# A change to a kernel

A Trainium2 kernel in Tile for eight cores. Each change is traced through the code before it is run; then its result is given, and at the end why.

## The inputs

From the reference program:

~~~python
kernel_name = 'mk_prb_d1_jaxref_r4_402321'
~~~

The reference program's inputs, by name, type and shape, before any split over the cores:

~~~text
L0_attn_x: bfloat16 [2, 4096, 256]
L0_attn_W_el: bfloat16 [256, 24]
L0_attn_b_el: bfloat16 [24]
L0_attn_W_le: bfloat16 [24, 256]
L0_attn_b_le: bfloat16 [256]
L0_ffn_w1: bfloat16 [256, 1024]
L0_ffn_b1: bfloat16 [1024]
L0_ffn_w2: bfloat16 [1024, 256]
L0_ffn_b2: bfloat16 [256]
~~~

## The kernel

This version passes the check below.

~~~python
import math
import ml_dtypes
import numpy as np
import concourse.bass as bass
import concourse.tile as tile
from concourse import mybir
from concourse.libnrt import (
    PhysicalAddress,
    get_dma_mask_from_physical,
    logical_to_physical_core_id,
)
N_CORES = 8
D_MODEL = 256
D_HID = 1024
N_TOK = 8192
TOK = N_TOK // N_CORES
P = 128
NT = TOK // P
NQ = 4
TQ = NT // NQ
NG = NT // 4
QTOK = TQ * P
NB = 24
HB = D_HID // P
CW = D_MODEL + NB
N_WARM = 10
PE = mybir.EngineType.PE
ACT = mybir.EngineType.Activation
DVE = mybir.EngineType.DVE
BF = mybir.dt.bfloat16
F32 = mybir.dt.float32
ALU = mybir.AluOpType
ACTF = mybir.ActivationFunctionType
AX = mybir.AxisListType
POOL = mybir.EngineType.Pool
SP = mybir.EngineType.SP
GOLAY_A = np.array(
    [
        [1, 1, 1, 0, 1, 1, 1, 0, 0, 0, 1, 1],
        [1, 1, 0, 1, 1, 1, 0, 0, 0, 1, 1, 0],
        [1, 0, 1, 1, 1, 0, 0, 0, 1, 1, 0, 1],
        [0, 1, 1, 1, 0, 0, 0, 1, 1, 0, 1, 1],
        [0, 0, 0, 0, 1, 1, 1, 1, 1, 1, 1, 1],
        [1, 1, 1, 1, 0, 0, 0, 0, 0, 0, 0, 0],
        [0, 0, 0, 0, 1, 1, 1, 1, 0, 0, 0, 0],
        [1, 1, 0, 0, 1, 1, 0, 0, 1, 1, 0, 0],
        [1, 0, 1, 0, 1, 0, 1, 0, 1, 0, 1, 0],
        [0, 1, 0, 1, 0, 1, 0, 1, 0, 1, 0, 1],
        [1, 0, 0, 1, 1, 0, 0, 1, 1, 0, 0, 1],
        [0, 1, 1, 0, 0, 1, 1, 0, 0, 1, 1, 0],
    ],
    dtype=np.float32,
)
def input_shard_spec():
    return {}
def _bf16_consts():
    n = np.arange(D_MODEL)
    ang = 2.0 * np.pi * np.outer(n, n) / D_MODEL
    hart = (np.cos(ang) + np.sin(ang)) / 16.0
    hart = hart.reshape(2, P, D_MODEL).transpose(1, 0, 2)
    return np.ascontiguousarray(hart).astype(ml_dtypes.bfloat16)
def _small_consts():
    hmat = np.concatenate([GOLAY_A.T, np.eye(12, dtype=np.float32)], axis=1)
    chk = np.zeros((P, 48), np.float32)
    for t in range(4):
        chk[32 * t : 32 * t + NB, 12 * t : 12 * t + 12] = hmat.T
    packed = np.ascontiguousarray(np.concatenate([np.eye(P), chk], axis=1).astype(ml_dtypes.bfloat16))
    packed = packed.view(np.float32)
    p = np.arange(P)
    e = p[:, None] * 8 + np.arange(8)[None, :]
    sc = np.array([2.0, 4.0, 8.0, 16.0, 32.0])
    inside = e[:, None, :] < (sc * sc)[None, :, None]
    limit = np.where(inside, 0.0, -3.0e38)
    lx = np.log(sc)
    den = 5.0 * np.sum(lx * lx) - np.sum(lx) ** 2
    coef = -(5.0 * lx - np.sum(lx)) / den
    val = e + 1.0
    table = coef[None, :, None] * np.log(val)[:, None, :]
    k = np.stack([p, p + P], axis=1)
    ka = np.abs(np.where(k < 128, k, k - 256)) / 256.0 + 1e-08
    base = np.concatenate([np.pi - ka, np.pi / 2 + ka], axis=1)
    slope = np.concatenate([-1.0 - 0.5 * ka, -1.0 - 0.1 * ka * ka], axis=1)
    quad = np.full((P, 4), -0.2)
    parts = [limit.reshape(P, 40), val, table.reshape(P, 40), base, slope, quad]
    return np.concatenate([packed] + [a.astype(np.float32) for a in parts], axis=1)
def kernel(tc: tile.TileContext, ins: dict, outs: list) -> None:
    nc = tc.nc
    out = outs[0]
    x = ins["L0_attn_x"][:, :, :].rearrange("b s d -> (b s) d")
    hart_d = nc.inline_tensor(_bf16_consts(), name="hart_c")
    cf_np = _small_consts()
    cf_d = nc.inline_tensor(cf_np, name="cf")
    CF = cf_np.shape[1]
    with (
        tc.sbuf_pool(name="sb", bufs=1) as sb,
        tc.psum_pool(name="ps_t", bufs=1) as ps_t,
        tc.psum_pool(name="ps_h", bufs=4) as ps_h,
        tc.psum_pool(name="ps_o", bufs=2) as ps_o,
        tc.psum_pool(name="ps_m", bufs=1) as ps_m,
    ):
        xs = sb.tile([P, 8], BF, name="xs")
        cf = sb.tile([P, CF], F32, name="cf_s")
        xt = [sb.tile([P, n, D_MODEL], BF, name=f"x{i}") for i, n in enumerate((1, 1, TQ, NT - 2 * TQ))]
        def xtile(t):
            return xt[t][:, 0, :] if t < 2 else xt[2][:, t - 2, :] if t < 4 else xt[3][:, t - 4, :]
        def xtiles(a, b):
            return xt[2][:, a - 2 : b - 2, :] if a < 4 else xt[3][:, a - 4 : b - 4, :]
        w1 = [sb.tile([P, 2, D_HID // 2], BF, name=f"w1{i}") for i in range(2)]
        w2 = sb.tile([P, HB, D_MODEL], BF, name="w2")
        hx = sb.tile([P, 2, D_MODEL], BF, name="hx")
        wel = sb.tile([P, 2, NB], BF, name="wel")
        b1r = sb.tile([HB, P], BF, name="b1r")
        belb = sb.tile([P, NB], BF, name="belb")
        w4b = sb.tile([P, D_MODEL], BF, name="w4b")
        w4 = sb.tile([P, D_MODEL], BF, name="w4")
        w1v = ins["L0_ffn_w1"][:, :].rearrange("(c p) h -> p c h", p=P)
        nc.scalar.dma_start(out=xs[:], in_=x[0:4, :].rearrange("r (p e) -> (r p) e", e=8))
        hh = D_HID // 2
        for arm in tc.SwitchCoreId([SP], n=256):
            rank = arm.logical % N_CORES
            xm = x[rank * TOK : (rank + 1) * TOK, :].rearrange("(p t) d -> p t d", t=NT)
            for t in range(TQ):
                nc.sync.dma_start(out=xt[t][:], in_=xm[:, t : t + 1, :])
            nc.sync.dma_start(out=cf[:], in_=cf_d[:, :])
            nc.sync.dma_start(out=xt[2][:], in_=xm[:, TQ : 2 * TQ, :])
            nc.sync.dma_start(out=w1[0][:], in_=w1v[:, :, 0:hh])
            nc.sync.dma_start(out=w1[1][:], in_=w1v[:, :, hh:])
            nc.sync.dma_start(out=xt[3][:], in_=xm[:, 2 * TQ :, :])
        nc.sync.dma_start(out=hx[:], in_=hart_d[:, :, :])
        nc.sync.dma_start(out=w2[:], in_=ins["L0_ffn_w2"][:, :].rearrange("(c p) d -> p c d", p=P))
        nc.sync.dma_start(
            out=belb[:], in_=ins["L0_attn_b_el"][:].rearrange("(o n) -> o n", o=1).broadcast_to([P, NB])
        )
        warm = sb.tile([P, 256], BF, name="warm")
        nc.vector.memset(warm[:], 0.0)
        rowavg = sb.tile([P, P], BF, name="rowavg")
        nc.vector.memset(rowavg[:], 0.0)
        blkavg = sb.tile([P, 4], BF, name="blkavg")
        nc.vector.memset(blkavg[:], 0.0)
        for r in range(4):
            nc.vector.memset(rowavg[32 * r : 32 * r + 32, 32 * r : 32 * r + 32], 1.0 / D_MODEL)
        for b, n in enumerate((1, 2, 8, 32)):
            nc.vector.memset(blkavg[0:n, b : b + 1], 0.25 ** (b + 1))
        ones_b = sb.tile([P, P], BF, name="ones_b")
        nc.vector.memset(ones_b[:], 1.0)
        ones = sb.tile([P, P], F32, name="ones")
        nc.vector.memset(ones[:], 1.0)
        neg_half = sb.tile([P, 4], F32, name="neg_half")
        nc.vector.memset(neg_half[:], -0.5)
        eps = sb.tile([P, 1], F32, name="eps")
        nc.vector.memset(eps[:], 1e-05)
        junk = sb.tile([P, 3], F32, name="junk")
        nc.vector.memset(w4[:], 0.0)
        nc.vector.memset(w4b[:], 0.0)
        bits = [sb.tile([P, 4, 32], BF, name=f"bits{g}") for g in range(NG)]
        for g in range(NG):
            nc.vector.memset(bits[g][:], 1.0)
        nc.gpsimd.dma_start(out=b1r[:], in_=ins["L0_ffn_b1"][:].rearrange("(c p) -> c p", p=P))
        nc.gpsimd.dma_start(out=wel[:], in_=ins["L0_attn_W_el"][:, :].rearrange("(c p) n -> p c n", p=P))
        for t in range(4):
            nc.sync.dma_start(out=w4[32 * t : 32 * t + NB, :], in_=ins["L0_attn_W_le"][:, :])
        for i, b in enumerate(("L0_attn_b_le", "L0_ffn_b2")):
            nc.sync.dma_start(
                out=w4[NB + i : P : 32, :], in_=ins[b][:].rearrange("(o d) -> o d", o=1).broadcast_to([4, D_MODEL])
            )
        o = 0
        def cut(n):
            nonlocal o
            o += n
            return cf[:, o - n : o]
        packed = cut(P // 2 + 24).bitcast(BF)
        ident, chk = packed[:, 0:P], packed[:, P : P + 48]
        limit = cut(40).rearrange("p (b e) -> p b e", b=5)
        val = cut(8)
        table = cut(40)
        base, slope, quad = cut(4), cut(4), cut(4)
        pw = ps_o.tile([P, 512], F32, name="po")
        def warm_up(n):
            for _ in range(n):
                nc.tensor.matmul(pw[:, 0:256], lhsT=warm[:, 0:P], rhs=warm[:], start=True, stop=True)
        xnT = [sb.tile([P, 2, n * P], BF, name=f"xnT{q}") for q, n in enumerate((TQ, TQ, 2 * TQ))]
        mv = [sb.tile([P, 2], F32, name=f"mv{t}") for t in range(2)] + [None] * (NT - 2)
        rstd = [sb.tile([P, 1], F32, name=f"rstd{t}") for t in range(2)] + [None] * (NT - 2)
        mv4 = sb.tile([P, 4, 2], F32, name="mv4")
        rstd4 = sb.tile([P, 4], F32, name="rstd4")
        xn = [sb.tile([P, D_MODEL], BF, name=f"xn{t}") for t in range(NT)]
        mv2 = sb.tile([P, 2, 2], F32, name="mv2b")
        rstd2 = sb.tile([P, 2], F32, name="rstd2b")
        for t in range(2, NT):
            m, r, o = (mv2, rstd2, t - 2) if t < 4 else (mv4, rstd4, t - 4)
            mv[t], rstd[t] = m[:, o, :], r[:, o : o + 1]
        bst = [sb.tile([P, 6], F32, name=f"bst{t}") for t in range(NT)]
        def stats(t):
            nc.vector.bn_stats(out=bst[t][:], in_=xtile(t))
        def aggr(t):
            nc.vector.bn_aggr(out=mv[t][:], in_=bst[t][:])
        def root_act(t):
            nc.scalar.activation(
                out=rstd[t][:], in_=mv[t][:, 1:2], func=ACTF.Abs_reciprocal_sqrt, bias=eps[:], scale=1.0
            )
        def root_pool(r, v, n):
            nc.gpsimd.tensor_scalar(out=r, in0=v, scalar1=1e-05, scalar2=None, op0=ALU.add)
            nc.gpsimd.tensor_tensor(out=r, in0=r, in1=neg_half[:, 0:n], op=ALU.pow)
        def root_eps(t):
            nc.vector.tensor_scalar(out=rstd[t], in0=mv[t][:, 1:2], scalar1=1e-05, scalar2=None, op0=ALU.add)
            nc.gpsimd.tensor_tensor(out=rstd[t], in0=rstd[t], in1=neg_half[:, 0:1], op=ALU.pow)
        def norm(t):
            nc.vector.tensor_scalar(
                out=xn[t][:],
                in0=xtile(t),
                scalar1=mv[t][:, 0:1],
                scalar2=rstd[t][:],
                op0=ALU.subtract,
                op1=ALU.mult,
            )
        def new_pt():
            pt = ps_t.tile([P, 1024], BF, name="pt")
            return pt, pt[:, 0 : 2 * QTOK].rearrange("p (c t) -> p c t", c=2)
        def turn(t, ptv):
            tt = t % TQ
            for c in range(2):
                nc.tensor.transpose(ptv[:, c, tt * P : (tt + 1) * P], xn[t][:, c * P : (c + 1) * P], ident)
        pm = ps_m.tile([P, 512], F32, name="pm")
        mean = sb.tile([P, 5], F32, name="mean")
        xl = sb.tile([P, 5, 8], F32, name="xl")
        above = sb.tile([P, 5, 8], BF, name="above")
        hit = sb.tile([P, 5, 8], F32, name="hit")
        hsum = sb.tile([P, 1], F32, name="hsum")
        dd = sb.tile([P, 1], F32, name="dd")
        arg = sb.tile([P, 4], F32, name="arg")
        sn = sb.tile([P, 4], F32, name="sn")
        g = sb.tile([P, 2], F32, name="g")
        def dim_sums():
            pv = pm[:, 0:40].rearrange("p (b e) -> p b e", b=5)
            for b in range(5):
                lhsT = rowavg[:] if b == 4 else blkavg[:, b : b + 1].broadcast_to([P, P])
                n = 4 if b == 0 else 8
                nc.tensor.matmul(pv[:, b, 0:n], lhsT=lhsT, rhs=xs[:, 0:n], start=True, stop=True)
        def dim_means():
            pv = pm[:, 0:40].rearrange("p (b e) -> p b e", b=5)
            nc.vector.tensor_reduce(out=mean[:, 0:1], in_=pv[:, 0, 0:4], axis=AX.X, op=ALU.add)
            nc.vector.tensor_reduce(out=mean[:, 1:5], in_=pv[:, 1:5, :], axis=AX.X, op=ALU.add)
        def dim_mask():
            nc.gpsimd.tensor_tensor(out=xl[:], in0=xs[:].unsqueeze(1).broadcast_to([P, 5, 8]), in1=limit, op=ALU.add)
        def dim_above():
            nc.vector.tensor_tensor(
                out=above[:], in0=xl[:], in1=mean[:].unsqueeze(2).broadcast_to([P, 5, 8]), op=ALU.is_gt
            )
        def dim_count():
            for e in range(8):
                nc.tensor.matmul(pm[:, 40:45], lhsT=ones_b[:], rhs=above[:, :, e], start=e == 0, stop=e == 7)
        def dim_hit():
            nc.vector.tensor_tensor(
                out=hit[:],
                in0=val.unsqueeze(1).broadcast_to([P, 5, 8]),
                in1=pm[:, 40:45].unsqueeze(2).broadcast_to([P, 5, 8]),
                op=ALU.is_equal,
            )
        def dim_fit():
            hf = hit[:].rearrange("p b e -> p (b e)")
            nc.vector.scalar_tensor_tensor(
                out=hf, in0=hf, scalar=1.0, in1=table, op0=ALU.mult, op1=ALU.mult, accum_out=hsum[:]
            )
            nc.tensor.matmul(pm[:, 45:46], lhsT=ones[:], rhs=hsum[:], start=True, stop=True)
        def dim_clip():
            nc.vector.tensor_scalar(out=dd[:], in0=pm[:, 45:46], scalar1=1.0, scalar2=2.0, op0=ALU.max, op1=ALU.min)
        def horner(c0, c1):
            nc.vector.scalar_tensor_tensor(out=arg[:], in0=c0, scalar=dd[:], in1=c1, op0=ALU.mult, op1=ALU.add)
        hTs = [sb.tile([P, HB, n * P], BF, name=f"hT{q}") for q, n in enumerate((TQ, TQ, 2 * TQ))]
        def place(t):
            q = min(t // TQ, 2)
            return q, slice((t - q * TQ) * P, (t - q * TQ + 1) * P)
        def w1_of(hb, c):
            hh = HB // 2
            return w1[hb // hh][:, c, (hb % hh) * P : (hb % hh + 1) * P]
        def mm1_mul(ph, q, hh, ts):
            for i in range(2):
                for c in range(2):
                    nc.tensor.matmul(
                        ph[:, i, ts], lhsT=w1_of(2 * hh + i, c), rhs=xnT[q][:, c, ts], start=c == 0, stop=c == 1
                    )
        def mm1_act(ph, q, hh):
            for i in range(2):
                hb = 2 * hh + i
                nc.scalar.activation(
                    out=hTs[q][:, hb, :], in_=ph[:, i, :], func=ACTF.Gelu, bias=b1t[:, hb : hb + 1], scale=1.0
                )
        def mm1(q, hh):
            ph = ps_h.tile([P, 2, QTOK], F32, name="ph")
            mm1_mul(ph, q, hh, slice(0, QTOK))
            mm1_act(ph, q, hh)
        def mm1_some(ph, per, hbs, ts):
            n = ts.stop - ts.start
            phv = ph[:].rearrange("p a t -> p (a t)").rearrange("p (i t) -> p i t", t=n)
            for hb in hbs:
                for c in range(2):
                    nc.tensor.matmul(
                        phv[:, hb % per, :], lhsT=w1_of(hb, c), rhs=xnT[2][:, c, ts], start=c == 0, stop=c == 1
                    )
            for hb in hbs:
                nc.scalar.activation(
                    out=hTs[2][:, hb, ts], in_=phv[:, hb % per, :], func=ACTF.Gelu, bias=b1t[:, hb : hb + 1], scale=1.0
                )
        def mm1_pair(hh):
            ph = ps_h.tile([P, 2, QTOK], F32, name="ph")
            mm1_some(ph, 2, range(2 * hh, 2 * hh + 2), slice(0, QTOK))
        def mm1_half(t, hf):
            ph = ps_h.tile([P, 2, QTOK], F32, name="ph")
            mm1_some(ph, 4, range(4 * hf, 4 * hf + 4), slice((t - 4) * P, (t - 3) * P))
        b1t = sb.tile([P, HB], F32, name="b1t")
        nbel = sb.tile([P, NB], F32, name="nbel")
        hg = sb.tile([P, 2, D_MODEL], BF, name="hg")
        hwg = sb.tile([P, 2, NB], BF, name="hwg")
        cm = sb.tile([P, 2, D_MODEL], BF, name="cm")
        lm = sb.tile([P, 2, NB], BF, name="lm")
        cT = [sb.tile([P, P], BF, name=f"cT{g}") for g in range(NG)]
        def golay(gi):
            b = bits[gi]
            bf = b[:].rearrange("p t n -> p (t n)")
            pl = ps_m.tile([P, 512], F32, name="pm")
            plv = pl[:, 0 : 4 * 32].rearrange("p (t n) -> p t n", n=32)
            for t in range(4):
                q, ts = place(4 * gi + t)
                for c in range(2):
                    nc.tensor.matmul(
                        plv[:, t, 0:NB],
                        lhsT=xnT[q][:, c, ts],
                        rhs=lm[:, c, :],
                        start=c == 0,
                        stop=c == 1,
                    )
            nc.vector.tensor_tensor(
                out=b[:, :, 0:NB],
                in0=plv[:, :, 0:NB],
                in1=nbel[:].unsqueeze(1).broadcast_to([P, 4, NB]),
                op=ALU.is_gt,
            )
            yield
            bT = sb.tile([P, P], BF, name=f"bT{gi}")
            pt = ps_m.tile([P, 512], F32, name="pm")[:, 0 : P // 2].bitcast(BF)
            nc.tensor.transpose(pt, bf, ident)
            nc.vector.tensor_copy(out=bT[:], in_=pt)
            yield
            pk = ps_m.tile([P, 512], F32, name="pm")
            nc.tensor.matmul(pk[:, 0:48], lhsT=bT[:], rhs=chk, start=True, stop=True)
            syn = sb.tile([P, 4, 12], BF, name=f"syn{gi}")
            nc.vector.tensor_scalar(
                out=syn[:].rearrange("p t n -> p (t n)"), in0=pk[:, 0:48], scalar1=0.5, scalar2=None, op0=ALU.is_gt
            )
            wt = sb.tile([P, 4], F32, name=f"wt{gi}")
            yield
            nc.vector.tensor_reduce(out=wt[:], in_=syn[:], axis=AX.X, op=ALU.add)
            yield
            nc.vector.scalar_tensor_tensor(
                out=syn[:],
                in0=wt[:].unsqueeze(2).broadcast_to([P, 4, 12]),
                scalar=3.5,
                in1=syn[:],
                op0=ALU.is_le,
                op1=ALU.mult,
            )
            yield
            nc.vector.tensor_tensor(out=b[:, :, 0:12], in0=b[:, :, 0:12], in1=syn[:], op=ALU.not_equal)
            yield
            pt = ps_m.tile([P, 512], F32, name="pm")[:, 0 : P // 2].bitcast(BF)
            nc.tensor.transpose(pt, bf, ident)
            nc.vector.tensor_copy(out=cT[gi][:], in_=pt)
            yield
        def mm2_hb(t, dst, hb, start, stop=False):
            q, ts = place(t)
            nc.tensor.matmul(dst, lhsT=hTs[q][:, hb, ts], rhs=w2[:, hb, :], start=start, stop=stop)
        def mm2_lin(t, dst):
            q, ts = place(t)
            for c in range(2):
                nc.tensor.matmul(dst, lhsT=xnT[q][:, c, ts], rhs=cm[:, c, :], start=False, stop=False)
        def mm2_fix(t, dst, start, stop, d=slice(0, D_MODEL)):
            r = slice(32 * (t % 4), 32 * (t % 4) + 32)
            nc.tensor.matmul(dst, lhsT=cT[t // 4][r, :], rhs=w4[r, d], start=start, stop=stop)
        chunks = [(0, 2)] + [(t, t + 1) for t in range(2, NT)]
        osb = [sb.tile([P, b - a, D_MODEL], BF, name=f"o{a}") for a, b in chunks]
        otile = [osb[k][:, t - a, :] for k, (a, b) in enumerate(chunks) for t in range(a, b)]
        def new_po():
            return ps_o.tile([P, TQ, D_MODEL], F32, name="po")
        def add_x(t, po):
            nc.vector.tensor_tensor(out=otile[t], in0=po[:, t % TQ, :], in1=xtile(t), op=ALU.add)
        def mm2_rest(t, po):
            dst = po[:, t % TQ, :]
            mm2_lin(t, dst)
            for hb in range(HB):
                mm2_hb(t, dst, hb, False, hb == HB - 1)
        t0, t1 = slice(0, P), slice(P, 2 * P)
        COLS = (slice(0, D_MODEL // 2), slice(D_MODEL // 2, D_MODEL))
        with tc.manual_schedule(engines={PE, ACT, DVE, POOL}):
            nc.scalar.activation(out=junk[:, 0:1], in_=eps[:], func=ACTF.Abs_reciprocal_sqrt)
            warm_up(N_WARM)
            dim_sums()
            warm_up(6)
            stats(0)
            aggr(0)
            root_act(0)
            dim_means()
            stats(1)
            dim_mask()
            norm(0)
            aggr(1)
            root_act(1)
            dim_above()
            pt0, ptv0 = new_pt()
            turn(0, ptv0)
            nc.scalar.copy(out=xnT[0][:, :, t0], in_=ptv0[:, :, t0])
            nc.scalar.activation(out=junk[:, 1:2], in_=eps[:], func=ACTF.Sin)
            dim_count()
            warm_up(1)
            stats(2)
            norm(1)
            turn(1, ptv0)
            dim_hit()
            aggr(2)
            root_pool(rstd[2], mv[2][:, 1:2], 1)
            phs0 = [ps_h.tile([P, 2, QTOK], F32, name="ph") for hh in range(HB // 2)]
            mm1_mul(phs0[0], 0, 0, t0)
            dim_fit()
            ptb = pm[:, 256 : 256 + HB // 2].bitcast(BF)
            nc.tensor.transpose(ptb, b1r[:], ident[0:HB, 0:HB])
            mm1_mul(phs0[1], 0, 1, t0)
            stats(3)
            nc.vector.tensor_copy(out=xnT[0][:, :, t1], in_=ptv0[:, :, t1])
            dim_clip()
            aggr(3)
            horner(quad, slope)
            root_eps(3)
            horner(arg[:], base)
            nc.scalar.activation(out=sn[:], in_=arg[:], func=ACTF.Sin, scale=1.0)
            nc.scalar.activation(out=junk[:, 2:3], in_=eps[:], func=ACTF.Gelu)
            nc.gpsimd.tensor_tensor(out=g[:], in0=sn[:, 0:2], in1=sn[:, 2:4], op=ALU.mult)
            nc.vector.tensor_copy(out=b1t[:], in_=ptb)
            norm(2)
            norm(3)
            for hh in range(2):
                mm1_mul(phs0[hh], 0, hh, t1)
                mm1_act(phs0[hh], 0, hh)
            mm1_mul(phs0[2], 0, 2, slice(0, QTOK))
            mm1_act(phs0[2], 0, 2)
            pt1, ptv1 = new_pt()
            turn(2, ptv1)
            mm1_mul(phs0[3], 0, 3, slice(0, QTOK))
            mm1_act(phs0[3], 0, 3)
            hwp = pm[:, 64 : 64 + 2 * NB].rearrange("p (c n) -> p c n", c=2)
            for kb in range(2):
                for jb in range(2):
                    nc.tensor.matmul(
                        hwp[:, kb, :],
                        lhsT=hx[:, jb, kb * P : (kb + 1) * P],
                        rhs=wel[:, jb, :],
                        start=jb == 0,
                        stop=jb == 1,
                    )
            nc.vector.tensor_copy(out=xnT[1][:, :, t0], in_=ptv1[:, :, t0])
            turn(3, ptv1)
            for kb in range(2):
                nc.vector.tensor_scalar(
                    out=hg[:, kb, :], in0=hx[:, kb, :], scalar1=g[:, kb : kb + 1], scalar2=None, op0=ALU.mult
                )
            nc.vector.tensor_copy(out=xnT[1][:, :, t1], in_=ptv1[:, :, t1])
            nc.vector.tensor_tensor(
                out=hwg[:], in0=hwp, in1=g[:].unsqueeze(2).broadcast_to([P, 2, NB]), op=ALU.mult
            )
            def filtered(dst, src):
                for jb in range(2):
                    for kb in range(2):
                        nc.tensor.matmul(
                            dst[:, jb, :],
                            lhsT=hx[:, kb, jb * P : (jb + 1) * P],
                            rhs=src[:, kb, :],
                            start=kb == 0,
                            stop=kb == 1,
                        )
            ph4 = new_po()
            mm1_mul(ph4, 1, 0, t0)
            pc = new_po()
            filtered(pc, hg)
            lmp = pm[:, 128 : 128 + 2 * NB].rearrange("p (c n) -> p c n", c=2)
            filtered(lmp, hwg)
            mm1_mul(ph4, 1, 0, t1)
            ph5 = new_pt()[0][:].bitcast(F32).rearrange("p (i t) -> p i t", i=2)
            mm1_mul(ph5, 1, 1, slice(0, QTOK))
            mm1_act(ph5, 1, 1)
            mm1_act(ph4, 1, 0)
            nc.gpsimd.tensor_scalar(out=nbel[:], in0=belb[:], scalar1=-1.0, scalar2=None, op0=ALU.mult)
            stats(4)
            stats(5)
            nc.vector.tensor_copy(out=lm[:], in_=lmp)
            aggr(4)
            aggr(5)
            root_pool(rstd4[:, 0:2], mv4[:, 0:2, 1], 2)
            nc.vector.tensor_copy(out=cm[:, 0, :], in_=pc[:, 0, :])
            nc.vector.tensor_copy(out=cm[:, 1, :], in_=pc[:, 1, :])
            g0 = golay(0)
            next(g0)
            po = new_po()
            def mm2_both(hb):
                for t in range(2):
                    mm2_hb(t, po[:, t, :], hb, hb == 0 and t == 0)
            mm1(1, 2)
            mm2_both(0)
            stats(6)
            stats(7)
            next(g0)
            aggr(6)
            aggr(7)
            root_pool(rstd4[:, 2:4], mv4[:, 2:4, 1], 2)
            nc.gpsimd.tensor_copy(out=w4b[32:64, :], in_=w4[32:64, :])
            norm(4)
            norm(5)
            for hb in range(1, 4):
                mm2_both(hb)
            next(g0)
            mm1(1, 3)
            next(g0)
            next(g0)
            next(g0)
            mm2_both(4)
            pt4, ptv4 = new_pt()
            turn(4, ptv4)
            turn(5, ptv4)
            nc.vector.tensor_copy(out=xnT[2][:, :, 0:QTOK], in_=ptv4)
            mm2_both(5)
            mm2_both(6)
            norm(6)
            next(g0)
            norm(7)
            mm2_both(7)
            mm2_lin(0, po[:, 0, :])
            pt6 = ps_m.tile([P, 512], F32, name="pm")[:, 0:QTOK].bitcast(BF).rearrange("p (c t) -> p c t", c=2)
            turn(6, pt6)
            mm2_lin(1, po[:, 1, :])
            turn(7, pt6)
            nc.vector.tensor_copy(out=xnT[2][:, :, QTOK:], in_=pt6)
            po2 = new_po()
            po3 = new_pt()[0][:].bitcast(F32).rearrange("p (c d) -> p c d", c=2)
            mm2_fix(0, po[:, 0, :], False, False)
            mm2_fix(2, po2[:, 0, :], True, False)
            mm2_fix(3, po3[:, 1, :], True, False)
            nc.tensor.matmul(po[:, 1, :], lhsT=cT[0][:], rhs=w4b[:], start=False, stop=True)
            for t in range(2):
                add_x(t, po)
            mm2_lin(2, po2[:, 0, :])
            for hb in range(4):
                mm2_hb(2, po2[:, 0, :], hb, False)
            mm1_pair(0)
            g1 = golay(1)
            next(g1)
            mm1_pair(1)
            next(g1)
            for hb in range(4, HB):
                mm2_hb(2, po2[:, 0, :], hb, False, hb == HB - 1)
            next(g1)
            next(g1)
            mm1_pair(2)
            next(g1)
            next(g1)
            add_x(2, po2)
            mm2_rest(3, po3)
            next(g1)
            add_x(3, po3)
            mm1_pair(3)
            pos = [new_po(), new_po()]
            pos.append(ps_m.tile([P, 512], F32, name="pm")[:].rearrange("p (c d) -> p c d", c=2))
            pos.append(new_pt()[0][:].bitcast(F32).rearrange("p (c d) -> p c d", c=2))
            for t in range(4, NT - 1):
                mm2_fix(t, pos[t - 4][:, t % TQ, :], True, False)
            mm2_rest(4, pos[0])
            add_x(4, pos[0])
            for hf in range(2):
                mm1_half(6, hf)
            mm2_rest(5, pos[1])
            add_x(5, pos[1])
            mm1_half(7, 0)
            mm2_rest(6, pos[2])
            add_x(6, pos[2])
            mm1_half(7, 1)
            last = NT - 1
            q, ts = place(last)
            for d, po in zip(COLS, (pos[3], new_po())):
                dst = po[:, 0, 0 : D_MODEL // 2]
                mm2_fix(last, dst, True, False, d)
                for c in range(2):
                    nc.tensor.matmul(dst, lhsT=xnT[q][:, c, ts], rhs=cm[:, c, d], start=False, stop=False)
                for hb in range(HB):
                    nc.tensor.matmul(dst, lhsT=hTs[q][:, hb, ts], rhs=w2[:, hb, d], start=False, stop=hb == HB - 1)
                nc.vector.tensor_tensor(out=otile[last][:, d], in0=dst, in1=xtile(last)[:, d], op=ALU.add)
        groups = [[(1, 8)]] * 3 + [[(1, 4), (4, 8)]] * 4
        parts = [(k, lo, hi) for k in range(len(chunks)) for lo, hi in groups[k]]
        recv = [
            sb.tile([P, hi - lo, chunks[k][1] - chunks[k][0], D_MODEL], BF, name=f"recv{k}_{lo}") for k, lo, hi in parts
        ]
        outv = out[:, :, :].rearrange("b s d -> (b s) d").rearrange("(r p t) d -> p r t d", r=N_CORES, p=P)
        with tc.collective(
            replica_groups=[list(range(N_CORES))], shared_outs=[r[:] for r in recv], sems=len(parts)
        ) as cc:
            for arm in tc.SwitchCoreId([POOL, SP], n=256):
                rank = arm.logical % N_CORES
                phys0 = logical_to_physical_core_id(arm.logical - rank, arm.node_id_4, trn_type="TRN2")
                pa0 = PhysicalAddress.from_phys(phys0, node_id=arm.node_id_4)
                if rank == 0:
                    cc.wait_entry_barrier(synchronizes=[r[:] for r in recv])
                    for i, (k, lo, hi) in enumerate(parts):
                        a, b = chunks[k]
                        if lo == 1:
                            nc.sync.dma_start(out=outv[:, 0, a:b, :], in_=osb[k][:])
                        cols = COLS if b == NT else (slice(0, D_MODEL),)
                        n_in = 0
                        for r in range(lo, hi):
                            ps = logical_to_physical_core_id(arm.logical - rank + r, arm.node_id_4, trn_type="TRN2")
                            n_in += bin(get_dma_mask_from_physical(ps, phys0)).count("1")
                        cc.wait_inc(cc.sems[i], n_in * len(cols), acquire=[recv[i][:]])
                        nc.sync.dma_start(out=outv[:, lo:hi, a:b, :], in_=recv[i][:])
                else:
                    mask = get_dma_mask_from_physical(arm.pa.phys, phys0)
                    for i, (k, lo, hi) in enumerate(parts):
                        if not lo <= rank < hi:
                            continue
                        for d in COLS if chunks[k][1] == NT else (slice(0, D_MODEL),):
                            cc.remote_dma(
                                recv[i][:, rank - lo, :, d],
                                osb[k][:, :, d],
                                remote_sem=cc.sems[i],
                                pid=pa0.pnc,
                                routing_id=pa0.rid,
                                dma_engine_mask=mask,
                            )
~~~

## The check

Each version is built for the chip and then run in the instruction-level simulator with its race detector on. The run must end, and the outputs must be finite and agree with the reference within bounds. A version can fail by a data race, a semaphore race, a deadlock, NaN or inf, wrong values, a read of memory that it has not written, or a refusal by the build. The simulator fills memory that was never written with NaN and refuses most reads of bytes that still belong to an earlier tile. Tile gives a tile its slot at its first write; tiles of one tag take their slots in the order in which the code first writes them, while other ready work may be reordered; a deadlock over slots is found when the kernel is built.

## Change 1, to the kernel above

~~~diff
--- before.py
+++ after.py
@@ -157,8 +157,10 @@
             nc.vector.memset(bits[g][:], 1.0)
         nc.gpsimd.dma_start(out=b1r[:], in_=ins["L0_ffn_b1"][:].rearrange("(c p) -> c p", p=P))
         nc.gpsimd.dma_start(out=wel[:], in_=ins["L0_attn_W_el"][:, :].rearrange("(c p) n -> p c n", p=P))
-        for t in range(4):
-            nc.sync.dma_start(out=w4[32 * t : 32 * t + NB, :], in_=ins["L0_attn_W_le"][:, :])
+        nc.sync.dma_start(
+            out=w4[:].rearrange("(t n) d -> t n d", t=4)[:, 0:NB, :],
+            in_=ins["L0_attn_W_le"][:, :].rearrange("(o n) d -> o n d", o=1).broadcast_to([4, NB, D_MODEL]),
+        )
         for i, b in enumerate(("L0_attn_b_le", "L0_ffn_b2")):
             nc.sync.dma_start(
                 out=w4[NB + i : P : 32, :], in_=ins[b][:].rearrange("(o d) -> o d", o=1).broadcast_to([4, D_MODEL])
@@ -567,7 +569,7 @@
             pos = [new_po(), new_po()]
             pos.append(ps_m.tile([P, 512], F32, name="pm")[:].rearrange("p (c d) -> p c d", c=2))
             pos.append(new_pt()[0][:].bitcast(F32).rearrange("p (c d) -> p c d", c=2))
-            for t in range(4, NT - 1):
+            for t in range(4, 6):
                 mm2_fix(t, pos[t - 4][:, t % TQ, :], True, False)
             mm2_rest(4, pos[0])
             add_x(4, pos[0])
@@ -576,19 +578,20 @@
             mm2_rest(5, pos[1])
             add_x(5, pos[1])
             mm1_half(7, 0)
-            mm2_rest(6, pos[2])
-            add_x(6, pos[2])
-            mm1_half(7, 1)
-            last = NT - 1
-            q, ts = place(last)
-            for d, po in zip(COLS, (pos[3], new_po())):
+            def mm2_cols(t, po, d):
+                q, ts = place(t)
                 dst = po[:, 0, 0 : D_MODEL // 2]
-                mm2_fix(last, dst, True, False, d)
+                mm2_fix(t, dst, True, False, d)
                 for c in range(2):
                     nc.tensor.matmul(dst, lhsT=xnT[q][:, c, ts], rhs=cm[:, c, d], start=False, stop=False)
                 for hb in range(HB):
                     nc.tensor.matmul(dst, lhsT=hTs[q][:, hb, ts], rhs=w2[:, hb, d], start=False, stop=hb == HB - 1)
-                nc.vector.tensor_tensor(out=otile[last][:, d], in0=dst, in1=xtile(last)[:, d], op=ALU.add)
+                nc.vector.tensor_tensor(out=otile[t][:, d], in0=dst, in1=xtile(t)[:, d], op=ALU.add)
+            mm2_cols(6, pos[2], COLS[0])
+            mm1_half(7, 1)
+            mm2_cols(6, pos[3], COLS[1])
+            mm2_cols(7, new_po(), COLS[0])
+            mm2_cols(7, new_po(), COLS[1])
         groups = [[(1, 8)]] * 3 + [[(1, 4), (4, 8)]] * 4
         parts = [(k, lo, hi) for k in range(len(chunks)) for lo, hi in groups[k]]
         recv = [
@@ -608,7 +611,7 @@
                         a, b = chunks[k]
                         if lo == 1:
                             nc.sync.dma_start(out=outv[:, 0, a:b, :], in_=osb[k][:])
-                        cols = COLS if b == NT else (slice(0, D_MODEL),)
+                        cols = COLS if a >= 6 else (slice(0, D_MODEL),)
                         n_in = 0
                         for r in range(lo, hi):
                             ps = logical_to_physical_core_id(arm.logical - rank + r, arm.node_id_4, trn_type="TRN2")
@@ -620,7 +623,7 @@
                     for i, (k, lo, hi) in enumerate(parts):
                         if not lo <= rank < hi:
                             continue
-                        for d in COLS if chunks[k][1] == NT else (slice(0, D_MODEL),):
+                        for d in COLS if chunks[k][0] >= 6 else (slice(0, D_MODEL),):
                             cc.remote_dma(
                                 recv[i][:, rank - lo, :, d],
                                 osb[k][:, :, d],
~~~

### Trace

1. Hunks in order.
   - Hunk 1: four DMAs into `w4` (rows 32t to 32t+23) become one, with destination `w4[:].rearrange("(t n) d -> t n d", t=4)[:, 0:NB, :]` and a broadcast DRAM source.
   - Hunk 2: the early `mm2_fix` covers t = 4, 5 instead of 4, 5, 6.
   - Hunk 3: tiles 6 and 7 are both done in column halves through `mm2_cols`, over `pos[2]` (tag `pm`), `pos[3]` (tag `pt`) and two new `po` tiles.
   - Hunks 4 and 5: the receiver's `cols` and the sender's loop take two halves for chunks whose start is at least 6.

2. Hunk 1, shapes. `w4` is [128, 256] bf16, so a row is 512 bytes. The split gives t = 4 and n = 32, cut to n = 24. The destination is [4, 24, 256] with steps, in elements of flat indexing, of 32 rows, 1 row and 1. The source is `L0_attn_W_le` as [1, 24, 256] broadcast to [4, 24, 256], with a step of 0 on the first dim. A source may repeat, and the destination names each element once. Shapes and dtypes agree as far as the lines show; a cast would already have been needed by the old DMAs on the same queue.

3. Hunk 1, addressing. Which partitions does the DMA reach? Dim 0 gives partitions 0, 32, 64 and 96. Dim 1 steps one whole row, which in flat indexing is the next partition. The Trainium skill's DMA page warns about exactly this: an SBUF-side pattern whose non-leading dim steps whole partitions builds and runs, but the partition is taken from dim 0 only and later steps are applied inside that partition's row. Its one exemption is a destination walked through a shape register, and no such register is named here.

4. The trips under that rule. For t = 0, n = 0, partition 0 gets row 0 of W_le, as intended. For t = 0, n = 1, the data goes to partition 0 at byte 512 past the start of `w4`, which is already past the tensor's row. For t = 1, n = 12, it goes to partition 32 at byte 6144. For t = 3, n = 23, it goes to partition 96 at byte 11776. So 23 of 24 rows in each group miss `w4`, and 11.5 KiB past it on four partitions is overwritten.

5. What `w4` then holds. `nc.vector.memset(w4[:], 0.0)` precedes the DMA, so rows 32t+1 to 32t+23 stay 0.0: finite, and written. The bias DMAs use `w4[NB + i : P : 32, :]`, whose only partition step is in dim 0, so rows 32t+24 and 32t+25 are right. `mm2_fix` reads `w4[r, d]` as the moving operand, and `w4b` copies `w4[32:64, :]`. Both would multiply 23 of the 24 corrected bits by zero. The biases and bit 0 remain, so the output lacks most of the `W_le` product for every token. That is a wrong value on every schedule.

6. What lies after `w4`? Tile places each tile at its first write, and the addresses are not printed. The memsets of `w4b` and `bits` follow that of `w4` in the code. If those tiles sit next in memory, the overrun meets writers that no dependency on `w4` orders, which a race detector could report. This depends on placement, and on whether the detector expands the pattern by bytes, so it is possible and not certain.

7. Could the build refuse? The same page says that the compiler rejects only the plain transposed form; this pattern is not transposed. A flat reading of the pattern in the simulator would instead land every row correctly. The printed lines do not settle which reading is used.

8. Hunks 2 and 3, slots. The tag `po` has two slots. `pos[0]` and `pos[1]` are first written by `mm2_fix(4)` and `mm2_fix(5)`, and are last read by `add_x(4)` and `add_x(5)`. Both adds precede the two `new_po()` calls for tile 7, so the new tiles have slots. `pos[2]` is first written by `mm2_cols(6, pos[2], COLS[0])`; the previous `pm` tile is the last of `golay(1)`, read by its copy to `cT[1]`. `pos[3]` follows `po3`, whose last read is `add_x(3)`. No cycle appears.

9. Hunk 3, accumulation. Each half opens with `mm2_fix(t, dst, True, False, d)`, adds two linear and eight hidden matmuls without a start, and closes at hb = 7. The four groups lie in four tiles, two live tiles never share a bank, and the written columns are 0:128 of each. For tile 6 the fix uses rows 64:96 of both `cT[1]` and `w4`, with equal start partitions.

10. Hunk 3, order. Tile 6 needs `mm1_half(6, 0)` and `mm1_half(6, 1)`, both issued before `mm2_rest(5, pos[1])`. Tile 7's first half comes after `mm1_half(7, 1)`. The adds write `otile[6][:, 0:128]` and `[:, 128:256]`, together the whole of `osb[5]`. `place` is called inside `mm2_cols`, so no stale `q, ts` is used.

11. Hunks 4 and 5, counts. The chunks are (0,2), (2,3), (3,4), (4,5), (5,6), (6,7), (7,8). The receiver's `a >= 6` and the sender's `chunks[k][0] >= 6` both select k = 5 and 6. For k = 5 with lo, hi = 4, 8, each of four ranks sends two DMAs, and the wait is `n_in * 2` on a semaphore belonging to that part alone. No smaller set of increments can meet it. For k = 6 nothing changes from before, and for k = 4 both sides keep one.

12. Weighing. The column split, slots and semaphore counts hold. The merged `w4` load is the fault: by the addressing rule of step 3 most rows of W_le never reach `w4`, and the zeros from the memset give finite, wrong results on every schedule. A race on the overrun bytes is possible and depends on placement. A pass remains open only if the pattern is read flat. The forecast is wrong values.

Verdict before the run: it gives wrong values (chance of passing: 38 in 100).

### Result

The version read memory that it had not written, or went out of bounds.

~~~text
concourse.bass_interp.WorkerFailure: Worker process crashed during simulation: 1 (exit code 1), 2 (exit code 1), 3 (exit code 1), 4 (exit code 1), 5 (exit code 1), 6 (exit code 1), 7 (exit code 1), 8 (exit code 1)
Worker 1 raised ValueError: w4_123: access pattern [[8192, 4], [1, 6144]] at element offset 0, with 2-byte elements, spans bytes [0, 12288) of each partition, counted from the tensor's first byte there, but the tensor's bytes there are [0, 512). On trn2 a run past the end does not wrap into the next partition: it lands on whatever is allocated after the tensor in the same one. Keep the access inside the tensor, or allocate one tensor that covers the whole range
(The other workers' errors are in this exception's `raised`, and on stderr.)
~~~

## Trying a fix

Steps 3 and 4 found this fault. In `w4_123`, 8192 is 32 rows of 256 elements, and 6144 is 24 rows merged into one run, or 12288 bytes against the tensor's 512. Partitions 32t to 32t+23 have no single step, so four DMAs are needed.

~~~diff
--- before.py
+++ after.py
@@ -158,8 +158,6 @@
         nc.gpsimd.dma_start(out=b1r[:], in_=ins["L0_ffn_b1"][:].rearrange("(c p) -> c p", p=P))
         nc.gpsimd.dma_start(out=wel[:], in_=ins["L0_attn_W_el"][:, :].rearrange("(c p) n -> p c n", p=P))
-        nc.sync.dma_start(
-            out=w4[:].rearrange("(t n) d -> t n d", t=4)[:, 0:NB, :],
-            in_=ins["L0_attn_W_le"][:, :].rearrange("(o n) d -> o n d", o=1).broadcast_to([4, NB, D_MODEL]),
-        )
+        for t in range(4):
+            nc.sync.dma_start(out=w4[32 * t : 32 * t + NB, :], in_=ins["L0_attn_W_le"][:, :])
         for i, b in enumerate(("L0_attn_b_le", "L0_ffn_b2")):
             nc.sync.dma_start(
~~~

Each DMA now takes its 24 partitions from dim 0 and stays inside the 512-byte rows of `w4`, so the refusal goes. The column split of tiles 6 and 7 is kept. It first runs now: its doubled counts for k = 5 could hide a second fault, but both sides match. The patch should pass. Chance of passing: 93 in 100.

The patched version passed the check.

The pass confirms that the fault is cured: each load steps partitions in dim 0 alone. The patch gives up the merged `w4` load and keeps the column halves, whose slots and counts passed. "so four DMAs are needed" is too strong: it holds for a plain access pattern that writes just these rows, but step 3 names an exemption, a destination walked through a shape register. The patched version was not run on a chip.

## Why change 1 failed

The deciding rule is in the message and in the Trainium skill's DMA page: an SBUF-side DMA takes its partition from dim 0 alone, and a run past the row's end does not wrap. The page measured such accesses on trn2, where they hit unrelated SBUF bytes, so on a chip the kernel would overwrite other data too. Before the change, each `w4[32 * t : 32 * t + NB, :]` stepped partitions in dim 0 only.

The trace in hindsight. Steps 3 and 4 found the lines, and their numbers hold: 23 rows × 512 = 11776 bytes past the tensor, 11.5 KiB. Step 5 went wrong with "That is a wrong value on every schedule". It assumed that the simulator would carry out the overrun and let the kernel finish with 23 of 24 rows zero. Step 12 repeated this as "finite, wrong results on every schedule". No output was compared.

Steps 6 and 7 asked about a race and a refusal by the build, but no step asked whether the simulator would reject the access as out of bounds. Step 4 had already placed bytes outside the 512-byte row, and the page says to keep the access inside the tensor, so that refusal should have been weighed. Step 7's "The printed lines do not settle which reading is used", and the chance of passing that step 12 kept open for a flat reading, should have given way to the page's own rule; the message confirms it.

The possible race of step 6 was not reported, and the printed error does not settle it. The patched version has no overrun to cause it. Its pass agrees with steps 8 to 11 on the slots, the accumulation, the order and the counts of the column split.

To carry over. When the SBUF side of a DMA, source or destination, is rearranged or built by hand, check that only dim 0 steps partitions and that the later dims stay within one row's bytes; a destination walked through a shape register may step partitions in later dims. If they do not, forecast a refusal of the access before wrong values.
